# Routed gated phase: re-timed row fills and sends, and a new split of the low-half subtractions between the vector and gpsimd engines

A Trainium2 kernel in raw Bass, reviewed for correctness before it was run.

## The reference

~~~python
import numpy as np
import jax
import jax.numpy as jnp
def _softmax(x, axis=-1):
    return jax.nn.softmax(x, axis=axis)
def _gelu(x):
    return jax.nn.gelu(x, approximate=True)
def _silu(x):
    return jax.nn.silu(x)
def _sigmoid(x):
    return jax.nn.sigmoid(x)
def _layernorm(x, axis=-1, eps=1e-05):
    m = jnp.mean(x, axis=axis, keepdims=True)
    v = jnp.var(x, axis=axis, keepdims=True)
    return (x - m) / jnp.sqrt(v + eps)
def _scatter_add(tgt, idx, src, axis=0):
    return tgt.at[idx].add(src)
def _segment_sum(src, seg, n):
    return jax.ops.segment_sum(src, seg, n)
kernel_name = 'mk_macaron_d2_jaxref_r8_7416b0'
def setup_inputs(seed: int=0):
    np.random.seed(seed)
    _w = jnp.asarray
    def _L0_attn_setup():
        import jax, jax.numpy as jnp
        import numpy as np
        EMBED_DIM = 128
        NUM_HEADS = 16
        HEAD_DIM = EMBED_DIM // NUM_HEADS
        NUM_FEATS = 32
        YAT_EPS = 0.1
        BATCH = 4
        SEQ = 512
        def _spherical_features(x, projection):
            x_norm = x / (jnp.linalg.norm(x, axis=-1, keepdims=True) + 1e-08)
            proj = jnp.einsum('bhsd,hfd->bhsf', x_norm, projection)
            return jax.nn.relu(proj) + YAT_EPS
        key = jax.random.key(seed)
        ks = jax.random.split(key, 6)
        s = 1.0 / np.sqrt(EMBED_DIM)
        return {'x': jax.random.normal(ks[0], (BATCH, SEQ, EMBED_DIM), jnp.float32), 'Wq': jax.random.normal(ks[1], (EMBED_DIM, EMBED_DIM), jnp.float32) * s, 'bq': jnp.zeros((EMBED_DIM,), jnp.float32), 'Wk': jax.random.normal(ks[2], (EMBED_DIM, EMBED_DIM), jnp.float32) * s, 'bk': jnp.zeros((EMBED_DIM,), jnp.float32), 'Wv': jax.random.normal(ks[3], (EMBED_DIM, EMBED_DIM), jnp.float32) * s, 'bv': jnp.zeros((EMBED_DIM,), jnp.float32), 'Wo': jax.random.normal(ks[4], (EMBED_DIM, EMBED_DIM), jnp.float32) * s, 'bo': jnp.zeros((EMBED_DIM,), jnp.float32), 'projection': jax.random.normal(ks[5], (NUM_HEADS, NUM_FEATS, HEAD_DIM), jnp.float32)}
    _L0_attn_in = _L0_attn_setup()
    def _L0_ffn_setup():
        import jax, jax.numpy as jnp
        import numpy as np
        DMODEL = 128
        N_EXPERTS = 32
        EXPERT_SIZE = 64
        N_HEADS = 4
        WEIGHT_SCALE = 1.0
        key = jax.random.key(seed)
        k0, k1, k2, k3 = jax.random.split(key, 4)
        x = jax.random.normal(k0, (2, 256, DMODEL), dtype=jnp.float32)
        expert_sel = jax.random.normal(k1, (N_EXPERTS, DMODEL), dtype=jnp.float32) * DMODEL ** (-0.5)
        keys = jax.random.normal(k2, (N_EXPERTS, DMODEL, EXPERT_SIZE), dtype=jnp.float32) * DMODEL ** (-0.5)
        values = jax.random.normal(k3, (N_EXPERTS, EXPERT_SIZE, DMODEL), dtype=jnp.float32) * (N_EXPERTS * EXPERT_SIZE) ** (-0.5)
        return {'x': x, 'expert_sel': expert_sel, 'keys': keys, 'values': values}
    _L0_ffn_in = _L0_ffn_setup()
    def _L1_attn_setup():
        import jax, jax.numpy as jnp
        import numpy as np
        import math
        D_K = 64
        key = jax.random.key(seed)
        ks = jax.random.split(key, 5)
        b, m, d, h, dk, dv = (8, 128, 128, 16, 64, 64)
        return {'x': jax.random.normal(ks[0], (b, m, d), dtype=jnp.float32), 'P_q': jax.random.normal(ks[1], (h, d, dk), dtype=jnp.float32) * 0.02, 'P_k': jax.random.normal(ks[2], (h, d, dk), dtype=jnp.float32) * 0.02, 'P_v': jax.random.normal(ks[3], (h, d, dv), dtype=jnp.float32) * 0.02, 'P_o': jax.random.normal(ks[4], (h, d, dv), dtype=jnp.float32) * 0.02}
    _L1_attn_in = _L1_attn_setup()
    def _L1_ffn_setup():
        import jax, jax.numpy as jnp
        import numpy as np
        B, S, D, F, E, K = (2, 256, 128, 512, 8, 2)
        key = jax.random.key(seed)
        ks = jax.random.split(key, 5)
        x = jax.random.normal(ks[0], (B, S, D), dtype=jnp.float32)
        Wg = jax.random.normal(ks[1], (D, E), dtype=jnp.float32) * 0.02
        W1 = jax.random.normal(ks[2], (E, D, F), dtype=jnp.float32) * 0.02
        b1 = jnp.zeros((E, F), dtype=jnp.float32)
        W2 = jax.random.normal(ks[3], (E, F, D), dtype=jnp.float32) * 0.02
        b2 = jnp.zeros((E, D), dtype=jnp.float32)
        return {'x': x, 'Wg': Wg, 'W1': W1, 'b1': b1, 'W2': W2, 'b2': b2}
    _L1_ffn_in = _L1_ffn_setup()
    _d = {'L0_attn_x': _L0_attn_in['x'], 'L0_attn_Wq': _L0_attn_in['Wq'], 'L0_attn_bq': _L0_attn_in['bq'], 'L0_attn_Wk': _L0_attn_in['Wk'], 'L0_attn_bk': _L0_attn_in['bk'], 'L0_attn_Wv': _L0_attn_in['Wv'], 'L0_attn_bv': _L0_attn_in['bv'], 'L0_attn_Wo': _L0_attn_in['Wo'], 'L0_attn_bo': _L0_attn_in['bo'], 'L0_attn_projection': _L0_attn_in['projection'], 'L0_ffn_expert_sel': _L0_ffn_in['expert_sel'], 'L0_ffn_keys': _L0_ffn_in['keys'], 'L0_ffn_values': _L0_ffn_in['values'], 'L1_attn_P_q': _L1_attn_in['P_q'], 'L1_attn_P_k': _L1_attn_in['P_k'], 'L1_attn_P_v': _L1_attn_in['P_v'], 'L1_attn_P_o': _L1_attn_in['P_o'], 'L1_ffn_Wg': _L1_ffn_in['Wg'], 'L1_ffn_W1': _L1_ffn_in['W1'], 'L1_ffn_b1': _L1_ffn_in['b1'], 'L1_ffn_W2': _L1_ffn_in['W2'], 'L1_ffn_b2': _L1_ffn_in['b2']}
    _x0 = _d['L0_attn_x']
    _d['L0_attn_x'] = jax.random.normal(jax.random.fold_in(jax.random.key(seed), 1), (4, 1024, 128), dtype=_x0.dtype)
    del _x0
    return _d
def reference(L0_attn_x, L0_attn_Wq, L0_attn_bq, L0_attn_Wk, L0_attn_bk, L0_attn_Wv, L0_attn_bv, L0_attn_Wo, L0_attn_bo, L0_attn_projection, L0_ffn_expert_sel, L0_ffn_keys, L0_ffn_values, L1_attn_P_q, L1_attn_P_k, L1_attn_P_v, L1_attn_P_o, L1_ffn_Wg, L1_ffn_W1, L1_ffn_b1, L1_ffn_W2, L1_ffn_b2):
    def _L0_attn_ref(x, Wq, bq, Wk, bk, Wv, bv, Wo, bo, projection):
        import jax, jax.numpy as jnp
        import numpy as np
        EMBED_DIM = 128
        NUM_HEADS = 16
        HEAD_DIM = EMBED_DIM // NUM_HEADS
        NUM_FEATS = 32
        YAT_EPS = 0.1
        BATCH = 4
        SEQ = 512
        def _spherical_features(x, projection):
            x_norm = x / (jnp.linalg.norm(x, axis=-1, keepdims=True) + 1e-08)
            proj = jnp.einsum('bhsd,hfd->bhsf', x_norm, projection)
            return jax.nn.relu(proj) + YAT_EPS
        b, s, _ = x.shape
        def heads(t):
            return jnp.transpose(t.reshape(b, s, NUM_HEADS, HEAD_DIM), (0, 2, 1, 3))
        Q = heads(x @ Wq + bq)
        K = heads(x @ Wk + bk)
        V = heads(x @ Wv + bv)
        Qp = _spherical_features(Q, projection)
        Kp = _spherical_features(K, projection)
        KV = jnp.einsum('bhsf,bhsd->bhfd', Kp, V)
        QKV = jnp.einsum('bhsf,bhfd->bhsd', Qp, KV)
        K_sum = jnp.sum(Kp, axis=2)
        normalizer = jnp.einsum('bhsf,bhf->bhs', Qp, K_sum)[..., None]
        normalizer = jnp.maximum(normalizer, 1e-06)
        out = QKV / normalizer
        out = jnp.transpose(out, (0, 2, 1, 3)).reshape(b, s, EMBED_DIM)
        return out @ Wo + bo
    def _L0_ffn_ref(x, expert_sel, keys, values):
        import jax, jax.numpy as jnp
        import numpy as np
        DMODEL = 128
        N_EXPERTS = 32
        EXPERT_SIZE = 64
        N_HEADS = 4
        WEIGHT_SCALE = 1.0
        B, S, D = x.shape
        xt = x.reshape(-1, D)
        N = xt.shape[0]
        sel_logits = jnp.einsum('nd,ed->ne', xt, expert_sel)
        gates = jax.nn.sigmoid(sel_logits)
        sel_val, sel_idx = jax.lax.top_k(gates, N_HEADS)
        gate_full = jnp.zeros_like(gates).at[jnp.arange(N)[:, None], sel_idx].set(sel_val)
        scores = jax.nn.relu(jnp.einsum('nd,edf->nef', xt, keys))
        scores = scores * gate_full[:, :, None]
        out = jnp.einsum('nef,efv->nv', scores, values)
        return out.reshape(B, S, -1)
    def _L1_attn_ref(x, P_q, P_k, P_v, P_o):
        import jax, jax.numpy as jnp
        import numpy as np
        import math
        D_K = 64
        m = x.shape[1]
        Q = jnp.einsum('bmd,hdk->bhmk', x, P_q)
        K = jnp.einsum('bmd,hdk->bhmk', x, P_k)
        V = jnp.einsum('bmd,hdv->bhmv', x, P_v)
        logits = jnp.einsum('bhmk,bhnk->bhmn', Q, K) * math.sqrt(D_K)
        causal = jnp.tril(jnp.ones((m, m), dtype=bool))
        logits = jnp.where(causal[None, None], logits, -jnp.inf)
        key_weights = jax.nn.softmax(logits, axis=-1)
        o = jnp.einsum('bhmm,bhmv->bhmv', key_weights, V)
        y = jnp.einsum('bhmv,hdv->bmd', o, P_o)
        return y
    def _L1_ffn_ref(x, Wg, W1, b1, W2, b2):
        import jax, jax.numpy as jnp
        import numpy as np
        B, S, D, F, E, K = (2, 256, 128, 512, 8, 2)
        b, s, d = x.shape
        e = Wg.shape[1]
        T = b * s
        C = 2 * K * T // e
        xt = x.reshape(T, d)
        logits = xt.astype(jnp.float32) @ Wg.astype(jnp.float32)
        gates = jax.nn.softmax(logits, axis=-1)
        idx1 = jnp.argmax(gates, axis=-1)
        mask1 = jax.nn.one_hot(idx1, e, dtype=gates.dtype)
        gate1 = jnp.sum(gates * mask1, axis=-1)
        logits2 = jnp.where(mask1 > 0, -jnp.inf, logits)
        idx2 = jnp.argmax(logits2, axis=-1)
        mask2 = jax.nn.one_hot(idx2, e, dtype=gates.dtype)
        gate2 = jnp.sum(gates * mask2, axis=-1)
        denom = gate1 + gate2 + 1e-09
        w1 = gate1 / denom
        w2 = gate2 / denom
        p1 = jnp.cumsum(mask1, axis=0) - mask1
        pos1 = jnp.sum(p1 * mask1, axis=-1).astype(jnp.int32)
        off = jnp.sum(mask1, axis=0)
        p2 = jnp.cumsum(mask2, axis=0) - mask2 + off[None, :]
        pos2 = jnp.sum(p2 * mask2, axis=-1).astype(jnp.int32)
        keep1 = (pos1 < C).astype(xt.dtype)
        keep2 = (pos2 < C).astype(xt.dtype)
        pos1 = jnp.clip(pos1, 0, C - 1)
        pos2 = jnp.clip(pos2, 0, C - 1)
        xe = jnp.zeros((e, C, d), dtype=xt.dtype)
        xe = xe.at[idx1, pos1].add(xt * keep1[:, None])
        xe = xe.at[idx2, pos2].add(xt * keep2[:, None])
        h = jax.nn.gelu(jnp.einsum('ecd,edf->ecf', xe, W1) + b1[:, None, :], approximate=False)
        ye = jnp.einsum('ecf,efd->ecd', h, W2) + b2[:, None, :]
        out = ye[idx1, pos1] * (w1 * keep1)[:, None] + ye[idx2, pos2] * (w2 * keep2)[:, None]
        return out.reshape(b, s, d)
    x = L0_attn_x
    x = x + 0.5 * _L0_ffn_ref(_layernorm(x, axis=-1), L0_ffn_expert_sel, L0_ffn_keys, L0_ffn_values)
    x = x + _L0_attn_ref(_layernorm(x, axis=-1), L0_attn_Wq, L0_attn_bq, L0_attn_Wk, L0_attn_bk, L0_attn_Wv, L0_attn_bv, L0_attn_Wo, L0_attn_bo, L0_attn_projection)
    x = x + 0.5 * _L0_ffn_ref(_layernorm(x, axis=-1), L0_ffn_expert_sel, L0_ffn_keys, L0_ffn_values)
    x = x + 0.5 * _L1_ffn_ref(_layernorm(x, axis=-1), L1_ffn_Wg, L1_ffn_W1, L1_ffn_b1, L1_ffn_W2, L1_ffn_b2)
    x = x + _L1_attn_ref(_layernorm(x, axis=-1), L1_attn_P_q, L1_attn_P_k, L1_attn_P_v, L1_attn_P_o)
    x = x + 0.5 * _L1_ffn_ref(_layernorm(x, axis=-1), L1_ffn_Wg, L1_ffn_W1, L1_ffn_b1, L1_ffn_W2, L1_ffn_b2)
    return x
_drawn_inputs = setup_inputs
def setup_inputs(seed=0):
    import zlib
    import numpy as np
    out = dict(_drawn_inputs(seed))
    spreads = {'L0_attn_bq': (0.0, 0.8),
     'L0_attn_bk': (0.0, 0.8),
     'L0_attn_bv': (0.0, 0.1),
     'L0_attn_bo': (0.0, 0.1),
     'L1_ffn_b1': (0.0, 0.463),
     'L1_ffn_b2': (0.0, 0.1)}
    factors = {'L1_attn_P_q': 8.0, 'L1_attn_P_k': 8.0, 'L1_attn_P_v': 6.32, 'L1_attn_P_o': 6.274}
    for name, (base, spread) in spreads.items():
        noise = np.random.default_rng([zlib.crc32(name.encode()), seed]).standard_normal(out[name].shape)
        drawn = base * np.exp(spread * noise) if base else spread * noise
        out[name] = jnp.asarray(drawn.astype(out[name].dtype))
    for name, factor in factors.items():
        out[name] = (out[name] * factor).astype(out[name].dtype)
    return out
~~~

## The kernel before

This version passed the check below.

Parts that the change does not touch are left out, as marked.

~~~python
from contextlib import ExitStack
import concourse.bass as bass
from concourse import mybir
F32 = mybir.dt.float32
F32R = mybir.dt.float32r
BF16 = mybir.dt.bfloat16
I32 = mybir.dt.int32
U32 = mybir.dt.uint32
ALU = mybir.AluOpType
ACT = mybir.ActivationFunctionType
AX = mybir.AxisListType
P = 128
BATCH, SEQ = 4, 1024
T = BATCH * SEQ
NT = T // P
BT = 4
BLK = BT * P
NB = T // BLK
LN_EPS = 1e-5
E0, F0, TOP0 = 32, 64, 4
NF0 = E0 * F0 // P
H0, HD0, FEAT0 = 16, 8, 32
NCH = H0 * FEAT0 // P
HPC = P // FEAT0
KVW = HPC * HD0
YAT_EPS, NORM_EPS, DEN_MIN = 0.1, 1e-8, 1e-6
E1, F1 = 8, 512
NF1 = E1 * F1 // P
CAP = 2 * 2 * T // E1
GATE_EPS = 1e-9
H1, DK = 16, 64
NF2 = H1 * DK // P
QT = SEQ // P
LOGIT_SCALE = 8.0
MASKED = -1e38
LO_ROW = 32
LAG = 4
SLOTS = 4
SPARSE = 2 * T // BLK + E1 - 1
REGION = T + BLK
ROWS = E1 * REGION + BLK
ROW = P + 1
NOWHERE = 1.0
MAGIC = 0x5F3759DF
def build(nc, I, out):
    top = ExitStack()
    def sb(name, shape, dt, stack=top):
        return stack.enter_context(nc.sbuf_tensor(name, shape, dt))
    held = []
    def sem(name):
        held.append(nc.alloc_semaphore(name))
# ... lines 52 to 90 left out
    rows = nc.dram_tensor("rows", [ROWS, ROW], F32, kind="Internal").ap()
    answers = nc.dram_tensor("answers", [2 * T, P], F32, kind="Internal").ap()
# ... lines 93 to 99 left out
    psum = top.enter_context(nc.psum_tensor("psum", [P, 8, BLK], F32))
# ... lines 101 to 111 left out
    LN_STEPS = 15
    def ln_step(e, i, k, step, xn_ready, nt=BT, keep=False):
# ... lines 114 to 140 left out
        elif k % 3 == 0:
            last = e.scalar_tensor_tensor(z, z, -0.5, v, ALU.mult, ALU.mult)
        else:
            last = e.scalar_tensor_tensor(y, z, 1.5, y, ALU.add, ALU.mult)
        last.then_inc(xn_ready if k == LN_STEPS - 1 else step, 1)
    room = gate[:].rearrange("p t e -> p (t e)")
    stats, aggr = (room[:, a * NT:(a + w) * NT].rearrange("p (t w) -> p t w", w=w) for a, w in ((0, 6), (6, 2)))
# ... lines 148 to 205 left out
    rawU = sb("rawU", [P, E0, F0], F32, setup_mem)
    rawD = sb("rawD", [P, NF0, P], F32, setup_mem)
    rawS = sb("rawS", [E0, P], F32, setup_mem)
    rawG = sb("rawG", [P, E1], F32, setup_mem)
# ... lines 210 to 232 left out
    NV = H1 * DK
# ... lines 234 to 237 left out
    def setup():
        XL = 4
# ... lines 240 to 242 left out
        S = {n: sem("s_" + n) for n in ("measured", "step", "xn_ready", "xT_done", "xh_done", "xl_done")}
        zeroed = sem("zeroed")
        NLOAD = 13 + P // E0
        def dealt(w):
            return w.rearrange("p (j k e) -> p j k e", j=NF0, e=E0)
        weights = ((dealt(f_uph), dealt(f_upl), rawU[:].rearrange("p e (j k) -> p j k e", j=NF0)),
                   (f_dnh, f_dnl, rawD[:].rearrange("p j d -> p (j d)")),
                   (w0[:, 0], w0[:, 1], rawA[:]))
# ... lines 251 to 254 left out
        with nc.Block() as block:
            @block.sync
            def _(sp):
# ... lines 258 to 264 left out
                sp.dma_start(rawU[:], I["L0_ffn_keys"].rearrange("e d f -> d e f")).then_inc(w_load, 16)
                values = I["L0_ffn_values"].rearrange("e (j k) d -> k e j d", j=NF0)
                for k in range(P // E0):
                    sp.dma_start(rawD[k * E0:(k + 1) * E0], values[k]).then_inc(w_load, 16)
# ... lines 269 to 383 left out
    GW = E0 + 8 - TOP0
    FILL = -1.0
# ... lines 386 to 392 left out
    def route_ffn(ph, load_moe):
        names = ("filled", "logit_done", "gate_in", "e_turned", "tok_in", "max_done", "top_set", "rest_set", "gate_set",
                 "gT_ps", "gT_hi", "gT_lo")
        S = {n: sem(f"{ph}_{n}") for n in names}
# ... lines 397 to 400 left out
        B_L, B_T, B_G = (0, 1), (2, 3), (4, 5)
        RAW = 4
# ... lines 403 to 517 left out
    CHOOSE, COUNT_AT = 21, 13
    N = NT * E1
    G, A = (hg[:, 0, k * N:(k + 1) * N].rearrange("p (t e) -> p t e", t=NT) for k in range(2))
    flat = gate[:].rearrange("p t e -> p (t e)")
    turned = flat[:, 0:BLK]
    L = flat[:, 3 * N:4 * N].rearrange("p (t e) -> p t e", t=NT)
# ... lines 524 to 533 left out
    def choose_step(dve, i, k, S, counts, first):
# ... lines 535 to 550 left out
        elif k in (2, 8):
            last = dve.tensor_reduce(most[:], (lg if k == 2 else rest)[:], AX.X, ALU.max)
        elif k in (3, 9):
            last = dve.tensor_tensor(eq[:], (lg if k == 3 else rest)[:], wide(most), ALU.is_equal)
        elif k in (4, 10):
            last = dve.tensor_tensor(eq[:], eq[:], back8, ALU.mult)
        elif k in (5, 11):
            last = dve.tensor_reduce(top_at[:], eq[:], AX.X, ALU.min)
        elif k in (6, 12):
            last = dve.tensor_tensor(m1 if k == 6 else m2, back8, wide(top_at), ALU.is_equal)
        elif k == 7:
            last = dve.scalar_tensor_tensor(rest[:], m1, -3e38, lg[:], ALU.mult, ALU.add)
# ... lines 563 to 577 left out
        elif k == 19:
            last = dve.tensor_copy(row_no[:], row_sum[:])
        else:
            last = dve.tensor_tensor(taken[:], shift[:], behind_e, ALU.add)
        last.then_inc(step, 1)
    def fill_row(dve, i, t, S, sent, first):
        if t == 0:
            dve.wait_ge(S["xn_ready"], i + 1)
            dve.wait_ge(S["rstep"], CHOOSE * i + CHOOSE)
        if not first:
            dve.wait_ge(sent[t], 32 * i)
        one = bass.ds(i * BT + t, 1)
        xn2 = x[:, one, :].to_broadcast([P, 2, P])
        dve.tensor_scalar(row[:, t, :, 0:P], xn2, kept_mean[:, one], kept_rs[:, one], ALU.subtract, ALU.mult)
        dve.tensor_copy(row[:, t, :, P:].bitcast(I32), answer[:, :, one])
        dve.tensor_copy(row_to[:, t, :], row_no[:, :, t]).then_inc(S["row_ready"], 1)
    def send_row(pool, i, t, S, sent, first):
        if not (first and t == 0):
            pool.wait_ge(S["spaced"], i * BT + t)
        pool.wait_ge(S["row_ready"], i * BT + t + 1)
        apart(pool, spare_p).then_inc(S["spaced"], 1)
        for c in range(2):
            pool.indirect_dma_start(rows, bass.IndirectOffsetOnAxis(ap=row_to[:, t, c:c + 1], axis=0), row[:, t, c, :],
                                    None).then_inc(sent[t], 16)
    def count_all(pe, S):
        pe.wait_ge(S["rstep"], CHOOSE * NB)
# ... lines 604 to 661 left out
    def blank_rows(sp, S):
        sp.wait_ge(S["n_set"], 1)
        for e in range(E1 + 1):
            n = sp.value_load(tokens_of[0:1, e:e + 1], min_val=0, max_val=T) if e < E1 else 0
            sp.dma_start(rows[bass.ds(n + e * REGION, BLK), :].rearrange("(t p) w -> p t w", p=P),
                         blank[:].unsqueeze(1).to_broadcast([P, BT, ROW])).then_inc(S["blanked"], 16)
        sp.wait_ge(S["blanked"], 16 * (E1 + 1))
    PAIRS = H1 // 2
    B_TURN, B_FORM, B_O = 0, 1, (4, 7)
# ... lines 671 to 673 left out
    def heads_load(sp, H):
        for w, n in ((raw_q, "q"), (raw_k, "k"), (raw_v, "v"), (raw_o, "o")):
            sp.dma_start(w.rearrange("p (h v) -> p h v", h=H1),
                         I["L1_attn_P_" + n].rearrange("h d v -> d h v")).then_inc(H[n + "_load"], 16)
    def heads_pe(pe, H):
        pe.wait_ge(H["q_load"], 16)
        pe.wait_ge(H["k_load"], 16)
        for g in range(PAIRS):
            for a in range(2):
                for k, w in enumerate((raw_q, raw_k)):
                    last = pe.transpose(bank(B_TURN)[0:DK, (2 * a + k) * P:(2 * a + k + 1) * P],
                                        w[:, (2 * g + a) * DK:(2 * g + a + 1) * DK], ident[:])
            last.then_inc(H["qk_turned"], 1)
            pe.wait_ge(H["qkT_ready"], g + 1)
            for a in range(2):
                last = pe.matmul(bank(B_FORM)[:, a * P:(a + 1) * P], qkT[:, 2 * a, :], qkT[:, 2 * a + 1, :],
                                 start=True, stop=True)
            last.then_inc(H["f_done"], 1)
        pe.wait_ge(H["o_dealt"], 1)
        for k in range(2):
            for q in range(BT):
                last = pe.transpose(tiles(B_O[k])[:, q, :], raw_v[:, (k * BT + q) * P:(k * BT + q + 1) * P], ident[:])
            last.then_inc(H["o_turned"], 1)
    def heads_act(act, H):
        for g in range(PAIRS):
            act.wait_ge(H["qk_turned"], g + 1)
            act.activation(qkT, bank(B_TURN)[0:DK, :].rearrange("p (k d) -> p k d", k=4), ACT.Copy).then_inc(H["qkT_ready"], 1)
            act.wait_ge(H["f_done"], g + 1)
            if g >= 2:
                act.wait_ge(H["f_lo"], g - 1)
            act.activation(form[g % 2], bank(B_FORM)[:, 0:2 * P], ACT.Copy, scale=LOGIT_SCALE).then_inc(H["f_out"], 1)
        act.wait_ge(H["o_load"], 16)
        act.wait_ge(H["v_split"], 1)
        act.activation(raw_v.rearrange("p (j h k) -> p j h k", j=NF2, h=H1),
                       raw_o.rearrange("p (h j k) -> p j h k", h=H1, j=NF2), ACT.Copy).then_inc(H["o_dealt"], 1)
        for k in range(2):
            act.wait_ge(H["o_turned"], k + 1)
            act.activation(o_h[:, k * BLK:(k + 1) * BLK], bank(B_O[k]), ACT.Copy).then_inc(H["o_hi"], 1)
    def heads_dve(dve, H):
        dve.wait_ge(H["v_load"], 16)
        v_in = raw_v.rearrange("p (h j k) -> p j h k", h=H1, j=NF2)
        v_hi, v_lo = (w.rearrange("p (j h k) -> p j h k", j=NF2, h=H1) for w in (v_h, v_l))
        dve.tensor_copy(v_hi, v_in).then_inc(H["v_cast"], 1)
        dve.wait_ge(H["v_cast"], 1)
        dve.tensor_tensor(v_lo, v_in, v_hi.bitcast(F32), ALU.subtract).then_inc(H["v_split"], 1)
        for g in range(PAIRS):
            two = slice(g * 2 * P, (g + 1) * 2 * P)
            dve.wait_ge(H["f_out"], g + 1)
            dve.tensor_copy(wreg[:, 2, two], form[g % 2]).then_inc(H["f_hi"], 1)
            dve.wait_ge(H["f_hi"], g + 1)
            dve.tensor_tensor(wreg[:, 3, two], form[g % 2], wreg[:, 2, two].bitcast(F32), ALU.subtract).then_inc(H["f_lo"], 1)
        for k in range(2):
            dve.wait_ge(H["o_hi"], k + 1)
            dve.tensor_tensor(o_l[:, k * BLK:(k + 1) * BLK], bank(B_O[k]), o_h[:, k * BLK:(k + 1) * BLK].bitcast(F32),
                              ALU.subtract).then_inc(H["o_lo"], 1)
    def gated(ph, nf, up, dn, picked, func, scale, route=False, load_heads=False):
        names = ["up_done", "g_done", "act_done", "hg_done", "hi_done", "lo_dve", "lo_pool", "dn_done", "oT_ready",
                 "back_done", "added", "xn_ready", "xT_done", "xh_done", "xl_done", "step"]
        if route:
            names += ["r_init", "logit_done", "lg_ready", "lg_turned", "rstep", "counted", "row_ready", "spaced",
                      "all_counted", "end_step", "exp_done", "n_set", "blanked"]
        S = {n: sem(f"{ph}_{n}") for n in names}
        sent = [sem(f"{ph}_sent{t}") for t in range(BT)] if route else []
        H = heads_sems() if load_heads else None
        B_UP, B_G, B_OUT, B_BACK, B_XT, B_R = (0, 1), (2, 3), (4, 7), 5, 5 if route else 6, 6
        RATE = 4 * NF0 // nf - 2 if route else 2
        AT_EVAC, AT_BACK, AT_ADD = nf + LAG, nf + LAG + 3, nf + LAG + 4
        AT_LN = AT_ADD + 1
        AT_XT = AT_LN + (LN_STEPS + RATE - 1) // RATE + 1
        AT_HIGH, AT_LOW = AT_XT + 1, AT_XT + 2
        AT_LOGIT, AT_LCOPY, AT_LTURN = AT_LOW + 1, AT_LOW + 2, AT_LOW + 3
        AT_CHOOSE = AT_LTURN + 1
        AT_COUNT = AT_CHOOSE + (COUNT_AT + RATE - 1) // RATE
        AT_PLACE = AT_COUNT + 1
        AT_FILL = AT_PLACE + (CHOOSE - COUNT_AT + RATE - 1) // RATE
        AT_SEND = AT_FILL + 1
        PEEL = 1 + (AT_SEND + BT - 1 if route else AT_LOW) // nf
        def tail_blocks(i, at, j, place):
            back_by = place // nf
            past = isinstance(i, int) and i - back_by >= NB
            return [(i - back_by, at == back_by)] if j == place % nf and at >= back_by and not past else []
        def all_blocks(e, one_block):
            for i in range(PEEL):
                one_block(i, i, i % 2)
            with e.Fori(0, (NB - PEEL) // 2) as g:
                for a in range(2):
                    one_block(2 * g + PEEL + a, PEEL, (PEEL + a) % 2)
            for i in range(NB - (NB - PEEL) % 2, NB + PEEL):
                one_block(i, PEEL, i % 2, i < NB)
        def col(w, j):
            return w[:, j * P:(j + 1) * P]
        def by_dve(j):
            return j % 4 == 2
        N_DVE = sum(by_dve(j) for j in range(nf))
        def lows(i, j):
            d = sum(by_dve(k) for k in range(j))
            return i * N_DVE + d, i * (nf - N_DVE) + j - d
        def wait_low(e, i, j):
            if by_dve(j):
                e.wait_ge(S["lo_dve"], lows(i, j)[0] + 1)
            else:
                e.wait_ge(S["lo_pool"], lows(i, j)[1] + 1)
        with nc.Block() as block:
            @block.tensor
            def _(pe):
                def up_product(i, j, at, odd):
                    n = i * nf + j
                    if at >= 1 or j >= 2:
                        pe.wait_ge(S["act_done"], n - 1)
                    product3(pe, bank(B_UP[j % 2]), col(up[0], j), col(up[1], j), i).then_inc(S["up_done"], 1)
                    if j == 0:
                        if at >= 2:
                            pe.wait_ge(S["hg_done"], n - nf)
                        pe.matmul(bank(B_G[odd]), pick[:, picked, :], gT[:, blk(i)], start=True,
                                  stop=True).then_inc(S["g_done"], 1)
                def down_product(i, j, at, odd):
                    n = i * nf + j
                    s = j % SLOTS
                    dst = bank(B_OUT[odd])
                    if j == 0 and at >= 2:
                        pe.wait_ge(S["oT_ready"], i - 1)
                    wait_low(pe, i, j)
                    pe.matmul(dst, col(dn[1], j), hh[:, s, :], start=(j == 0), stop=False)
                    pe.matmul(dst, col(dn[0], j), hl[:, s, :], start=False, stop=False)
                    last = pe.matmul(dst, col(dn[0], j), hh[:, s, :], start=False,
                                     stop=(j == nf - 1))
                    last.then_inc(S["dn_done"], 1)
                def back(i, first):
                    pe.wait_ge(S["oT_ready"], i + 1)
                    if not first:
                        pe.wait_ge(S["xl_done" if route else "added"], i)
                    for t in range(BT):
                        last = pe.transpose(tiles(B_BACK)[:, t, :], oT[:, t * P:(t + 1) * P], ident[:])
                    last.then_inc(S["back_done"], 1)
                def next_xT(i, first):
                    pe.wait_ge(S["xn_ready"], i + 1)
                    if not first:
                        pe.wait_ge(S["xl_done"], i)
                    for t in range(BT):
                        last = pe.transpose(tiles(B_XT)[:, t, :], xn[:, t, :], ident[:])
                    last.then_inc(S["xT_done"], 1)
                def logits_of(i, first):
                    pe.wait_ge(S["xl_done"], i + 1)
                    if not first:
                        pe.wait_ge(S["rstep"], CHOOSE * (i - 1) + CHOOSE - 5)
                    product3(pe, bank(B_R), routers[:, 0], routers[:, 1], i).then_inc(S["logit_done"], 1)
                def turn_logits(i):
                    pe.wait_ge(S["lg_ready"], i + 1)
                    for t in range(BT):
                        last = pe.transpose(tiles(B_R)[:, t, :], turned[:, t * P:(t + 1) * P], ident[:])
                    last.then_inc(S["lg_turned"], 1)
                def count(i):
                    pe.wait_ge(S["rstep"], CHOOSE * i + COUNT_AT)
                    chosen = m16[:, :, blk(i, BT)].rearrange("p (c e) t -> p e c t", c=2)
                    w = 2 * E1 * BT
                    for k, m in enumerate((before, onesb)):
                        last = pe.matmul(bank(B_R)[:, k * w:(k + 1) * w], m[:], chosen, start=True, stop=True)
                    last.then_inc(S["counted"], 1)
                def one_block(i, at, odd, live=True):
                    for j in range(nf):
                        if live:
                            up_product(i, j, at, odd)
                        if j < LAG and at >= 1 and (live or i == NB):
                            down_product(i - 1, j - LAG + nf, at - 1, 1 - odd)
                        if j >= LAG and live:
                            down_product(i, j - LAG, at, odd)
                        for k, first in tail_blocks(i, at, j, AT_BACK):
                            back(k, first)
                        for k, first in tail_blocks(i, at, j, AT_XT):
                            next_xT(k, first)
                        if route:
                            for k, first in tail_blocks(i, at, j, AT_LOGIT):
                                logits_of(k, first)
                            for k, first in tail_blocks(i, at, j, AT_LTURN):
                                turn_logits(k)
                            for k, first in tail_blocks(i, at, j, AT_COUNT):
                                count(k)
                all_blocks(pe, one_block)
                if route:
                    pe.wait_ge(S["hg_done"], NB * nf)
                    count_all(pe, S)
                if load_heads:
                    pe.wait_ge(S["act_done"], NB * nf)
                    heads_pe(pe, H)
            @block.scalar
            def _(act):
                def activate(i, j, first):
                    n = i * nf + j
                    act.wait_ge(S["up_done"], n + 1)
                    if not first or j >= 2:
                        act.wait_ge(S["hg_done"], n - 1)
                    act.activation(r[:, j % 2, :], bank(B_UP[j % 2]), func).then_inc(S["act_done"], 1)
                def high(i, j, first):
                    n = i * nf + j
                    act.wait_ge(S["hg_done"], n + 1)
                    if not first or j >= SLOTS:
                        act.wait_ge(S["dn_done"], n - SLOTS + 1)
                    act.activation(hh[:, j % SLOTS, :], hg[:, j % 2, :], ACT.Copy).then_inc(S["hi_done"], 1)
                def evacuate(i, odd, first):
                    act.wait_ge(S["dn_done"], nf * i + nf)
                    if not first:
                        act.wait_ge(S["back_done"], i)
# ... lines 876 to 884 left out
                def one_block(i, at, odd, live=True):
                    for j in range(nf):
                        if live:
                            activate(i, j, at == 0)
                        if j == 0 and at >= 1 and (live or i == NB):
                            high(i - 1, nf - 1, at == 1)
                        if j >= 1 and live:
                            high(i, j - 1, at == 0)
                        for k, first in tail_blocks(i, at, j, AT_EVAC):
                            evacuate(k, 1 - odd, first)
                        for k, first in tail_blocks(i, at, j, AT_HIGH):
                            next_high(k)
                        if route:
                            for k, first in tail_blocks(i, at, j, AT_LCOPY):
                                logits_out(k, first)
                all_blocks(act, one_block)
                if route:
                    act.wait_ge(S["end_step"], 2)
                    act.activation(G, A, ACT.Exp).then_inc(S["exp_done"], 1)
                if load_heads:
                    heads_act(act, H)
            @block.vector
            def _(dve):
                def apply_gate(i, j, at, odd):
                    n = i * nf + j
                    dve.wait_ge(S["act_done"], n + 1)
                    if j == 0:
                        dve.wait_ge(S["g_done"], i + 1)
                    if at >= 1 or j >= 2:
                        wait_low(dve, i - (j < 2), (j - 2) % nf)
                    dve.tensor_tensor(hg[:, j % 2, :], r[:, j % 2, :], bank(B_G[odd]), ALU.mult).then_inc(S["hg_done"], 1)
                def low(i, j, at):
                    n = i * nf + j
                    dve.wait_ge(S["hi_done"], n + 1)
                    if at >= 1 or j >= SLOTS:
                        dve.wait_ge(S["dn_done"], n - SLOTS + 1)
                    dve.tensor_tensor(hl[:, j % SLOTS, :], hg[:, j % 2, :], hh[:, j % SLOTS, :].bitcast(F32),
                                      ALU.subtract).then_inc(S["lo_dve"], 1)
                def add_residual(i, first):
                    dve.wait_ge(S["back_done"], i + 1)
                    xb = x[:, blk(i, BT), :]
                    dve.tensor_tensor(xb, xb, tiles(B_BACK), ALU.add).then_inc(S["added"], 1)
                def normalise(i, k, first):
                    if k == 0:
                        dve.wait_ge(S["added"], i + 1)
                    if k == LN_STEPS - 1 and not first:
                        dve.wait_ge(S["xT_done"], i)
                    ln_step(dve, i, k, S["step"], S["xn_ready"], keep=route)
                def next_low(i):
                    dve.wait_ge(S["xh_done"], i + 1)
                    dve.tensor_tensor(xl[:, blk(i)], bank(B_XT), xh[:, blk(i)].bitcast(F32),
                                      ALU.subtract).then_inc(S["xl_done"], 1)
                def one_block(i, at, odd, live=True):
                    for j in range(nf):
                        if live:
                            apply_gate(i, j, at, odd)
                            if j >= 1 and by_dve(j - 1):
                                low(i, j - 1, at)
                        for k, first in tail_blocks(i, at, j, AT_ADD):
                            add_residual(k, first)
                        for n in range(LN_STEPS):
                            for k, first in tail_blocks(i, at, j, AT_LN + n // RATE):
                                normalise(k, n, first)
                        for k, first in tail_blocks(i, at, j, AT_LOW):
                            next_low(k)
                        if route:
                            for n in range(CHOOSE):
                                place = AT_CHOOSE + n // RATE if n < COUNT_AT else AT_PLACE + (n - COUNT_AT) // RATE
                                for k, first in tail_blocks(i, at, j, place):
                                    choose_step(dve, k, n, S, bank(B_R), first)
                            for t in range(BT):
                                for k, first in tail_blocks(i, at, j, AT_FILL + t):
                                    fill_row(dve, k, t, S, sent, first)
                if route:
                    dve.tensor_scalar(taken[:], iota[:, 0:E1], float(REGION), None, ALU.mult).then_inc(S["r_init"], 1)
                    dve.memset(run[:, 0:1], 0.0).then_inc(S["r_init"], 1)
                    dve.wait_ge(S["r_init"], 2)
                all_blocks(dve, one_block)
                if route:
                    weights_and_experts(dve, S)
                if load_heads:
                    heads_dve(dve, H)
            @block.gpsimd
            def _(pool):
                def low(i, j, first):
                    n = i * nf + j
                    pool.wait_ge(S["hi_done"], n + 1)
                    if not first or j >= SLOTS:
                        pool.wait_ge(S["dn_done"], n - SLOTS + 1)
                    pool.tensor_tensor(hl[:, j % SLOTS, :], hg[:, j % 2, :], hh[:, j % SLOTS, :].bitcast(F32),
                                       ALU.subtract).then_inc(S["lo_pool"], 1)
                def one_block(i, at, odd, live=True):
                    for j in range(nf):
                        if live and not by_dve(j):
                            low(i, j, at == 0)
                        if route:
                            for t in range(BT):
                                for k, first in tail_blocks(i, at, j, AT_SEND + t):
                                    send_row(pool, k, t, S, sent, first)
                all_blocks(pool, one_block)
                for t in range(BT if route else 0):
                    pool.wait_ge(sent[t], 32 * NB)
            if route:
                @block.sync
                def _(sp):
                    if load_heads:
                        sp.wait_ge(S["dn_done"], NB * nf)
                        heads_load(sp, H)
                    blank_rows(sp, S)
    UNROLL = SEQ // BLK
    def square_sums(pe, dst):
        one_per_head = headones[:].rearrange("p (h d) -> p h d", d=HD0)[:, :, 0]
        for t in range(BT):
            last = pe.matmul(dst[:, t * H0:(t + 1) * H0], sq[:, t * P:(t + 1) * P], one_per_head, start=True, stop=True)
        return last
    def expand(act):
        return act.activation(nrm[:].rearrange("p (g d) -> p g d", d=HD0),
                              root[:].unsqueeze(2).to_broadcast([P, BT * H0, HD0]), ACT.Copy)
    def linear_kv():
        names = ("k_done", "v_done", "sq_ready", "vT_ready", "n_done", "root", "eps", "inv", "wide", "w_done",
                 "an_ready", "vt_done", "v_ready", "f_done", "f_ready", "kv_done", "kv_read")
        S = {n: sem(f"a0_{n}") for n in names}
        B_K, B_V, B_N, B_VT, B_F, B_KV, B_W = 0, 1, 2, 3, (4, 5), 6, 7
        kv = bank(B_KV)[:, 0:NCH * (KVW + 1)].rearrange("p (c w) -> p c w", c=NCH)
        def pipeline(e, step):
            for i in range(UNROLL):
                step(i, i - 1)
            with e.Fori(1, BATCH) as b:
                for u in range(UNROLL):
                    step(b * UNROLL + u, u - 1, b)
            step(NB, UNROLL - 1)
        with nc.Block() as block:
            @block.tensor
            def _(pe):
                def keys_values(i, first):
                    if not first:
                        pe.wait_ge(S["sq_ready"], i)
                    product3(pe, bank(B_K), w0[:, 0, 1], w0[:, 1, 1], i).then_inc(S["k_done"], 1)
                    if not first:
                        pe.wait_ge(S["vT_ready"], i)
                    product3(pe, bank(B_V), w0[:, 0, 2], w0[:, 1, 2], i).then_inc(S["v_done"], 1)
                def norms(i, first):
                    pe.wait_ge(S["sq_ready"], i + 1)
                    if not first:
                        pe.wait_ge(S["root"], i)
                    square_sums(pe, bank(B_N)).then_inc(S["n_done"], 1)
                def widen(i, first):
                    pe.wait_ge(S["wide"], i + 1)
                    if not first:
                        pe.wait_ge(S["an_ready"], i)
                    for t in range(BT):
                        last = pe.transpose(tiles(B_W)[:, t, :], nrm[:, t * P:(t + 1) * P], ident[:])
                    last.then_inc(S["w_done"], 1)
                def turn_values(i, first):
                    pe.wait_ge(S["vT_ready"], i + 1)
                    if not first:
                        pe.wait_ge(S["v_ready"], i)
                    for t in range(BT):
                        last = pe.transpose(tiles(B_VT)[:, t, :], vT[:, t * P:(t + 1) * P], ident[:])
                    last.then_inc(S["vt_done"], 1)
                def features(i, ts, first):
                    pe.wait_ge(S["an_ready"], i + 1)
                    for t in ts:
# ... lines 1048 to 1144 left out
    def linear_q():
# ... lines 1146 to 1148 left out
        S = {n: sem(f"a0q_{n}") for n in names}
        B_Q, B_W, B_N, B_OT, B_XT, B_Y, B_F, B_QKV = 0, 0, 1, 1, 2, 3, (4, 5), (6, 7)
        W = KVW + HPC
# ... lines 1152 to 1164 left out
        with nc.Block() as block:
# ... lines 1166 to 1263 left out
            def _(dve):
# ... lines 1265 to 1300 left out
                def step(i, odd, b):
# ... lines 1302 to 1305 left out
                    if there(i + 1):
# ... lines 1307 to 1310 left out
                        dve.reciprocal(root[:], root[:]).then_inc(S["inv"], 1)
                    else:
                        normalise(i - 3, (3,))
                    normalise(i - 3, (4, 5))
# ... lines 1315 to 1359 left out
    def moe_experts(ph):
        Q = F1 // P
        names = ("up_done", "act_done", "hi_done", "lo_done", "dn_done", "xt_done", "xh_done", "xl_done", "w_up", "w_dn",
                 "b1_set", "b2_set", "oT_ready", "back_done", "y_out", "spaced")
        S = {n: sem(f"{ph}_{n}") for n in names}
# ... lines 1365 to 1372 left out
        B_UP, B_OUT, B_BACK, B_XT = (0, 1, 2, 3), (4, 7), 5, 6
        UP_AT, DOWN_AT, LEAVE_AT = (0, 0), (1, 1), 2
# ... lines 1375 to 1392 left out
        with nc.Block() as block:
# ... lines 1394 to 1503 left out
            def _(dve):
# ... lines 1505 to 1540 left out
                def one(b):
                    last, nxt, out = b + -1, b + 1, b + -2
                    e_last, e_now, e_next = (
                        dve.value_load(expert_of[0:1, bass.ds(k.n + 1, 1)], min_val=0, max_val=E1 - 1) if k.there() else None
                        for k in (last, b, nxt))
                    for j in range(Q):
# ... lines 1547 to 1579 left out
    def moe_combine(ph, final):
        names = ("scaled", "summed", "added", "step", "measured", "xn_ready", "xT_done", "xh_done", "xl_done", "stored")
        S = {n: sem(f"{ph}_{n}") for n in names}
        AHEAD = 4
# ... lines 1584 to 1589 left out
        with nc.Block() as block:
# ... lines 1591 to 1597 left out
            def _(act):
# ... lines 1599 to 1606 left out
                if final:
                    for i in range(NB - 2, NB):
                        store(act, i)
                    act.wait_ge(S["stored"], 16 * NB)
                else:
                    for i in range(NB):
                        split_act(act, S, i)
# ... lines 1614 to 1651 left out
    def softmax_diagonal():
# ... lines 1653 to 1656 left out
        S = {n: sem(f"a1_{n}") for n in names}
        T, TURN = turn_sems("a1"), (0, 1, 2, 3)
        YH, YL = ([w[:].rearrange("p s n -> p (s n)")[:, k * SEQ:(k + 1) * SEQ] for k in range(2)] for w in (hh, hl))
        E = [r[:].rearrange("p s n -> p (s n)"), hg[:].rearrange("p s n -> p (s n)")]
        PER = BATCH
        ORDER = (7, 0, 1, 4, 6, 2, 5, 3)
        Y_AT = {0: 1, 3: 0}
        HIGH_AT = {0: 1, 2: 0}
        LOW_AT = {0: 1, 4: 0}
        BIG = [n for n, q in enumerate(ORDER) if q >= BT]
        PAIR = [k % 3 for k in range(PER * BT - 1)] + [1]
        def scores(b, n):
            q, odd = ORDER[n], b % 2
            if q >= BT:
                k = 2 * PAIR[b * BT + BIG.index(n)]
                return psum[:, k:k + 2, 0:(q + 1) * P // 2]
            k = 7 - odd if q != 3 else 6 + odd
            a = P if q == 1 else 0
            return psum[:, k:k + 1, a:a + (q + 1) * P]
        def y_bank(b, half):
# ... lines 1677 to 1682 left out
        with nc.Block() as block:
            @block.gpsimd
            def _(pool):
# ... lines 1686 to 1710 left out
                for b in range(PER):
                    unit(b, b, b < 2, 1 if b == PER - 2 else None)
                with pool.Fori(1, H1 - 1) as h:
                    for b in range(PER):
                        unit(h * PER + b, b, False, h + 1 if b == PER - 2 else None)
                for b in range(PER):
                    unit((H1 - 1) * PER + b, b, False, None)
            @block.tensor
            def _(pe):
# ... lines 1720 to 1751 left out
                def unit(u, b, first, last, w_count):
                    nonlocal last_unit
                    last_unit = last
                    for n in range(QT):
# ... lines 1756 to 1758 left out
                        if n in Y_AT and not last:
                            if Y_AT[n]:
                                if not first:
                                    pe.wait_ge(S["exp_done"], u * QT - QT + ORDER.index(2) + 1)
                                if b == PER - 1:
                                    pe.wait_ge(S["w_ready"], w_count)
                            else:
                                pe.wait_ge(S["y_lo"], 2 * u + 3)
                            product(u + 1, (b + 1) % PER, Y_AT[n])
# ... lines 1768 to 1813 left out
            def _(dve):
# ... lines 1815 to 1828 left out
                def unit(u, h, b, first, last):
                    for n, q in enumerate(ORDER):
# ... lines 1831 to 1837 left out
                        if n == 3 and not first:
                            weights(u - 1, h if b else h - 1, (b - 1) % PER)
                low(0, 0, 1)
                low(0, 0, 0)
# ... lines 1842 to 1855 left out
    rsum = sb("rsum", [P, QT], F32)
    ffn = dict(nf=NF0, up=(f_uph, f_upl), dn=(f_dnh, f_dnl), picked=0, func=ACT.Relu, scale=0.5)
    heads = dict(nf=NF2, up=(v_h, v_l), dn=(o_h, o_l), picked=1, func=ACT.Identity, scale=1.0)
    def moe(ph, final):
        moe_experts(ph + "e")
# ... lines 1861 to 1873 left out
    end_phase()
    gated("f1", route=True, load_heads=True, **ffn)
    end_phase()
    moe("m0", False)
    end_phase()
    softmax_diagonal()
    end_phase()
    gated("a1o", route=True, **heads)
    end_phase()
    moe("m1", True)
    top.close()
_INS = ['L0_attn_x', 'L0_attn_Wq', 'L0_attn_bq', 'L0_attn_Wk', 'L0_attn_bk', 'L0_attn_Wv', 'L0_attn_bv', 'L0_attn_Wo',
        'L0_attn_bo', 'L0_attn_projection', 'L0_ffn_expert_sel', 'L0_ffn_keys', 'L0_ffn_values', 'L1_attn_P_q',
        'L1_attn_P_k', 'L1_attn_P_v', 'L1_attn_P_o', 'L1_ffn_Wg', 'L1_ffn_W1', 'L1_ffn_b1', 'L1_ffn_W2', 'L1_ffn_b2']
_OUTS = [((BATCH, SEQ, P), 'float32')]
def kernel(**inputs):
# ... lines 1890 to 1895 left out
    for name in _INS:
        a = _np.ascontiguousarray(inputs[name])
        arrays[f"in_{name}_dram"] = a
        args[name] = nc.dram_tensor(f"in_{name}_dram", a.shape, _mybir.dt.from_np(a.dtype), kind="ExternalInput").ap()
    (shape, dtype), = _OUTS
    out = nc.dram_tensor("out_0_dram", shape, _mybir.dt.from_np(_np.dtype(dtype)), kind="ExternalOutput").ap()
# ... lines 1902 to 1905 left out
~~~

## The change

The routed `gated` phases spread the four row fills and sends of a block evenly over its chunks instead of issuing them in four consecutive places. `AT_FILL` is aligned so that each `send_row` lands on a chunk whose low-half subtraction the vector engine does, which leaves gpsimd free to issue the indirect DMAs. The normalise and choose steps of the 8-chunk phase are packed more densely (`RATE` 8). Fills now come ahead of the choose steps within a chunk.

~~~diff
--- before.py
+++ after.py
@@ -735,9 +735,11 @@
         S = {n: sem(f"{ph}_{n}") for n in names}
         sent = [sem(f"{ph}_sent{t}") for t in range(BT)] if route else []
         H = heads_sems() if load_heads else None
         B_UP, B_G, B_OUT, B_BACK, B_XT, B_R = (0, 1), (2, 3), (4, 7), 5, 5 if route else 6, 6
-        RATE = 4 * NF0 // nf - 2 if route else 2
+        RATE = 2 if nf == NF0 else 8
+        FREE = nf // BT // 2
+        APART = nf // BT
         AT_EVAC, AT_BACK, AT_ADD = nf + LAG, nf + LAG + 3, nf + LAG + 4
         AT_LN = AT_ADD + 1
         AT_XT = AT_LN + (LN_STEPS + RATE - 1) // RATE + 1
         AT_HIGH, AT_LOW = AT_XT + 1, AT_XT + 2
@@ -745,10 +747,11 @@
         AT_CHOOSE = AT_LTURN + 1
         AT_COUNT = AT_CHOOSE + (COUNT_AT + RATE - 1) // RATE
         AT_PLACE = AT_COUNT + 1
         AT_FILL = AT_PLACE + (CHOOSE - COUNT_AT + RATE - 1) // RATE
+        AT_FILL += (FREE - 1 - AT_FILL) % APART
         AT_SEND = AT_FILL + 1
-        PEEL = 1 + (AT_SEND + BT - 1 if route else AT_LOW) // nf
+        PEEL = 1 + (AT_SEND + (BT - 1) * APART if route else AT_LOW) // nf
         def tail_blocks(i, at, j, place):
             back_by = place // nf
             past = isinstance(i, int) and i - back_by >= NB
             return [(i - back_by, at == back_by)] if j == place % nf and at >= back_by and not past else []
@@ -762,9 +765,9 @@
                 one_block(i, PEEL, i % 2, i < NB)
         def col(w, j):
             return w[:, j * P:(j + 1) * P]
         def by_dve(j):
-            return j % 4 == 2
+            return j % APART == FREE if route else j % 4 == 2
         N_DVE = sum(by_dve(j) for j in range(nf))
         def lows(i, j):
             d = sum(by_dve(k) for k in range(j))
             return i * N_DVE + d, i * (nf - N_DVE) + j - d
@@ -947,15 +950,15 @@
                                 normalise(k, n, first)
                         for k, first in tail_blocks(i, at, j, AT_LOW):
                             next_low(k)
                         if route:
+                            for t in range(BT):
+                                for k, first in tail_blocks(i, at, j, AT_FILL + t * APART):
+                                    fill_row(dve, k, t, S, sent, first)
                             for n in range(CHOOSE):
                                 place = AT_CHOOSE + n // RATE if n < COUNT_AT else AT_PLACE + (n - COUNT_AT) // RATE
                                 for k, first in tail_blocks(i, at, j, place):
                                     choose_step(dve, k, n, S, bank(B_R), first)
-                            for t in range(BT):
-                                for k, first in tail_blocks(i, at, j, AT_FILL + t):
-                                    fill_row(dve, k, t, S, sent, first)
                 if route:
                     dve.tensor_scalar(taken[:], iota[:, 0:E1], float(REGION), None, ALU.mult).then_inc(S["r_init"], 1)
                     dve.memset(run[:, 0:1], 0.0).then_inc(S["r_init"], 1)
                     dve.wait_ge(S["r_init"], 2)
@@ -978,9 +981,9 @@
                         if live and not by_dve(j):
                             low(i, j, at == 0)
                         if route:
                             for t in range(BT):
-                                for k, first in tail_blocks(i, at, j, AT_SEND + t):
+                                for k, first in tail_blocks(i, at, j, AT_SEND + t * APART):
                                     send_row(pool, k, t, S, sent, first)
                 all_blocks(pool, one_block)
                 for t in range(BT if route else 0):
                     pool.wait_ge(sent[t], 32 * NB)
~~~

## The check

The check is the build for the chip, then a run in the instruction-level simulator with its race detector on. The run must end, and the outputs must be finite and agree with the reference within bounds. The ways it can end:

A. it passes
B. a data race: two accesses to the same memory (SBUF, PSUM or DRAM) that nothing orders, a PSUM bank conflict among them
C. a semaphore race: a wait that different increments can meet, or an increment or clear that is not ordered with a wait and can change what the wait sees
D. deadlock or hang: instructions wait on each other for ever, whether the build finds the cycle, the simulator stops, or the run times out
E. NaN or inf turns up in an output or on the way
F. wrong values: finite, but they differ from the reference by more than the check allows
G. a read of memory that was never written or still holds another tile's data, or an access out of bounds
H. the build refuses the kernel: no space, an operand or instruction that the hardware rules do not allow, or a check of the builder such as low-precision accumulation
I. the chip stops the program with an error

## The review, before the run

**Places, f1 (nf = 16).** `RATE` 2, `FREE` 2 and `APART` 4 give `AT_CHOOSE` 40, `AT_COUNT` 47, `AT_PLACE` 48 and `AT_FILL` 52, aligned to 53. Fills fall at 53, 57, 61, 65 and sends at 54, 58, 62, 66. `PEEL` becomes 5: five peeled blocks, one `Fori` trip of two, then blocks 7 to 12. The largest `back_by` is 4, so `first` is false from `at` = 5 on.

**Places, a1o (nf = 8).** `NF2` = 16·64/128 = 8, so `FREE` is 1 and `APART` is 2. `AT_CHOOSE` is 26, `AT_COUNT` 28, `AT_PLACE` 29, fills are at 30, 32, 34, 36 and sends at 31, 33, 35, 37. `PEEL` stays 5.

**row_no reuse.** The next block's step 19 rewrites `row_no`. In f1 it falls at 48 + 3 + 16 = 67, after the last fill at 65. In a1o it falls at 37, after 36. Both run on the vector engine, with choose steps chained on `rstep` before the rewrite. Safe.

**row, row_to, sent.** Each slot `t` waits `dve.wait_ge(sent[t], 32 * i)`, and each block adds 2·16 to it. `row_ready` and `spaced` stay in order, because the next block's first fill (69 in f1, 38 in a1o) follows the last one (65, 36). `kept_mean`, `kept_rs`, `answer` and `x` are read at the block's own columns. Safe.

**PSUM.** In a1o, banks 5 and 6 keep their guards. The next `back` is at 23, after `next_low` at 22. `logits_of` of the next block, at 31, needs choose step 15 (index), which runs at 29. Safe. f1 keeps its old `RATE`, and the unrouted phase keeps `j % 4 == 2`.

**Low halves: who computes which chunk.** This deserves the least trust. `by_dve` is now `j % APART == FREE if route else j % 4 == 2`. In f1 the set is still {2, 6, 10, 14}. In a1o it changes from {2, 6} to {1, 3, 5, 7}, and chunk 7 is the last chunk of the block.

The vector engine runs its share one chunk late, inside `for j in range(nf)`: `if j >= 1 and by_dve(j - 1):` then `low(i, j - 1, at)`. With j at most 7, that reaches chunks 0 to 6 only. The vector stream has no carry-over like the scalar engine's `high(i - 1, nf - 1, at == 1)`. The old sets never held `nf - 1`, so none was needed.

Gpsimd skips the chunk as well: `if live and not by_dve(j)`. So nobody computes chunk 7's low half in a1o.

**Counts in a1o.** `N_DVE` is 4, but each block increments `lo_dve` three times, for chunks 1, 3 and 5.

- Vector, block 1, j = 0: `apply_gate` waits for low(0, 6), which is gpsimd's. This is met.
- Vector, block 1, j = 1: `wait_low(dve, i - (j < 2), (j - 2) % nf)` is `wait_low(dve, 0, 7)`. `by_dve(7)` is true and `lows(0, 7)` is (3, 4), so the wait is `lo_dve` ≥ 4. The count is 3. The vector engine is the only incrementer and it stands at this wait, so it never moves.
- Tensor, block 1, j = 3: `down_product(0, 7, …)` needs the same `lo_dve` ≥ 4. Even without the vector wait, this one would never be met.
- `hg_done` stops at 9, and then the scalar engine and gpsimd run dry. The phase cannot end.

Chunk 7's `hl` slot is never read stale, because the tensor engine's wait comes first. Wrong values or a stale read therefore cannot precede the hang. The phases before a1o show no new race.

Chances: A 2%, B 2%, C 1%, D 92%, E 0.5%, F 1%, G 0.5%, H 0.5%, I 0.5%.

Forecast: D.

## The result

The version deadlocked.

~~~text
DeadlockException: Deadlock detected!
simulate(): machine quiescent with 41 timeline(s) still parked — deadlock:
  core 0 I-14671: parked on DeviceAcquire { device: Engine { engine: PE, component: WAIT_STAGE }, role: OTHER, parts: DeviceParts { mask: 65535, mode: 0 } }
  core 0 I-14671: parked on SemWait { wait: SyncWait { sync_type: semaphore, id: 105, ant_name: Some("a1o_lo_dve"), wait_mode: sem_ge_imm, wait_value: Some(4), wait_reg: None }, receive_overhead_ns: 29 }
  core 0 I-14672: parked on DeviceAcquire { device: Engine { engine: PE, component: WAIT_STAGE }, role: OTHER, parts: DeviceParts { mask: 65535, mode: 0 } }
  core 0 I-14673: parked on DeviceAcquire { device: Engine { engine: PE, component: WAIT_STAGE }, role: OTHER, parts: DeviceParts { mask: 65535, mode: 0 } }
  core 0 I-14675: parked on DeviceAcquire { device: Engine { engine: PE, component: WAIT_STAGE }, role: OTHER, parts: DeviceParts { mask: 65535, mode: 0 } }
  core 0 I-14676: parked on DeviceAcquire { device: Engine { engine: PE, component: WAIT_STAGE }, role: OTHER, parts: DeviceParts { mask: 65535, mode: 0 } }
  core 0 I-14677: parked on DeviceAcquire { device: Engine { engine: PE, component: WAIT_STAGE }, role: OTHER, parts: DeviceParts { mask: 65535, mode: 0 } }
  core 0 I-14679: parked on DeviceAcquire { device: Engine { engine: PE, component: WAIT_STAGE }, role: OTHER, parts: DeviceParts { mask: 65535, mode: 0 } }
  core 0 I-14680: parked on DeviceAcquire { device: Engine { engine: PE, component: WAIT_STAGE }, role: OTHER, parts: DeviceParts { mask: 65535, mode: 0 } }
  core 0 I-146
~~~

## The repair

A later version passed the same check. Against the failing version:

~~~diff
--- before.py
+++ after.py
@@ -731,19 +731,19 @@
                  "back_done", "added", "xn_ready", "xT_done", "xh_done", "xl_done", "step"]
         if route:
             names += ["r_init", "logit_done", "lg_ready", "lg_turned", "rstep", "counted", "row_ready", "spaced",
                       "all_counted", "end_step", "exp_done", "n_set", "blanked"]
         S = {n: sem(f"{ph}_{n}") for n in names}
         sent = [sem(f"{ph}_sent{t}") for t in range(BT)] if route else []
         H = heads_sems() if load_heads else None
         B_UP, B_G, B_OUT, B_BACK, B_XT, B_R = (0, 1), (2, 3), (4, 7), 5, 5 if route else 6, 6
         RATE = 2 if nf == NF0 else 8
-        FREE = nf // BT // 2
+        FREE = nf // BT - 2
         APART = nf // BT
         AT_EVAC, AT_BACK, AT_ADD = nf + LAG, nf + LAG + 3, nf + LAG + 4
         AT_LN = AT_ADD + 1
         AT_XT = AT_LN + (LN_STEPS + RATE - 1) // RATE + 1
         AT_HIGH, AT_LOW = AT_XT + 1, AT_XT + 2
         AT_LOGIT, AT_LCOPY, AT_LTURN = AT_LOW + 1, AT_LOW + 2, AT_LOW + 3
         AT_CHOOSE = AT_LTURN + 1
         AT_COUNT = AT_CHOOSE + (COUNT_AT + RATE - 1) // RATE
         AT_PLACE = AT_COUNT + 1
~~~

## Why

**The fault.** The change made two engines divide the chunks by a rule that can name the last chunk of a block, which the vector stream never serves. The lines are `FREE = nf // BT // 2`, `APART = nf // BT` and `return j % APART == FREE if route else j % 4 == 2`.

In `f1`, `nf` is 16, so `FREE` is 2 and `APART` is 4. The vector chunks are 2, 6, 10 and 14, as before. In `a1o`, `nf` is 8, so `FREE` is 1 and `APART` is 2. The vector chunks become 1, 3, 5 and 7; before the change they were 2 and 6.

The vector engine does its chunks one place late: `if j >= 1 and by_dve(j - 1):` followed by `low(i, j - 1, at)`. With `j` at most 7 this reaches chunk 6 at the latest. Gpsimd passes over chunk 7, because it runs `low` only under `if live and not by_dve(j):`. No engine issues the subtraction for chunk 7.

**The count.** In block 0 the vector stream increments `lo_dve` for chunks 1, 3 and 5, at places 2, 4 and 6. The count is 3.

- In code order the vector stream then passes block 0, place 7 and block 1, place 0, whose waits can be met, and comes to block 1, place 1. `apply_gate` calls `wait_low(dve, i - (j < 2), (j - 2) % nf)`, which is block 0, chunk 7. `lows(0, 7)` gives three vector chunks before it, so the wait is `lo_dve` ≥ 4. The next increment in this stream is `low(1, 1)` at place 2, behind the wait.
- In the tensor stream, block 1, place 3 runs `down_product` for block 0, chunk 7. Its `wait_low(pe, i, j)` also asks for 4.

No other tensor wait on `lo_dve` asks for 4. This agrees with the message, in which a PE instruction is parked on `a1o_lo_dve`, `sem_ge_imm`, value 4. The tensor engine waits for the vector engine, and the vector engine waits for an increment that no line before its wait supplies. The root is a missing producer.

With the vector engine stopped, `hg_done` stays at 9 and the scalar engine parks at `high(1, 1)`, which needs 10.

**The repair.** One line changes: `FREE = nf // BT - 2`. With `nf` 16 it is still 2. With `nf` 8 it is 0, so the vector chunks in `a1o` are 0, 2, 4 and 6. All four lie below `nf - 1`, and their subtractions run at places 1, 3, 5 and 7. Each block then adds 4 to `lo_dve`, which equals `N_DVE`. Chunk 7 goes to gpsimd. This cures the fault, since every chunk has a producer again.

The same line moves the alignment `AT_FILL += (FREE - 1 - AT_FILL) % APART`. In `a1o` the fills go from 30, 32, 34, 36 to 31, 33, 35, 37, and the sends to 32, 34, 36, 38. That keeps the sends on the vector's chunks but is not what ends the hang.

The last fill now shares place 37 with the next block's choose step 19, which rewrites `row_no`. The fills already stood ahead of the choose steps in the failing version, so the read still comes first. `RATE`, `PEEL` and that reordering stayed in the passing version and are not the cause.

Another possible cure would be a carry-over in the vector stream, like the scalar engine's `high(i - 1, nf - 1, at == 1)`; it was not run.

**Not settled.** The message is cut off, so the vector and scalar parks follow from the code and are not printed.

## On a chip

A chip should hang too: the vector engine waits for a fourth increment of `lo_dve` that only its own later instructions could give. This rests on the code and on the Trainium skill's page "Debugging Trainium Hangs", which names unsatisfiable semaphore waits as a cause of kernel-level hangs; it was not run on a chip.

## The review in hindsight

The forecast was right, and for the cause that the run shows. The deciding step was to write out the chunk set for both values of `nf` and then ask which engine issues each member: "With j at most 7, that reaches chunks 0 to 6 only." The wait for 4 matches the value in the tool's message; the count of 3 follows from the code and is not printed.

One sentence is wrong: "Even without the vector wait, this one would never be met." Without that wait the vector engine would go on to `low(1, 1)`. Its needs, `hi_done` ≥ 10 and `dn_done` ≥ 6, could be met, and its increment would bring `lo_dve` to 4. The tensor engine would then pass on the wrong increment and read slot 3 of `hl` without chunk 7's low half.

So "Chunk 7's hl slot is never read stale, because the tensor engine's wait comes first" holds only because the vector engine is itself stopped. This does not alter the forecast for the code as written.

## What to carry to other kernels

When a predicate deals work out between engines, list its members for every parameter set that calls the code, and check that each member is issued by exactly one stream. A stream that runs one place late does not serve the last index within its loop; if its set holds that index, it needs an extra step after the loop or a carry-over into the next block, or the index has to go to another stream, so check the set against `nf - 1`. Compare the increments per block with the number that the wait formula assumes. A semaphore that only counts does not say which item is done, so do not assume that a missing producer always stops the reader.
